# A change to a kernel

A Trainium2 kernel in raw Bass. Each change is traced through the code before it is run; then its result is given, and at the end why.

## The inputs

The reference program's inputs, by name, type and shape:

~~~text
L0_attn_x: float32 [8, 1024, 256]
L0_attn_w_down_q: float32 [128, 256]
L0_attn_w_down_kv: float32 [128, 256]
L0_attn_w_up_q: float32 [1024, 128]
L0_attn_w_up_k: float32 [1024, 128]
L0_attn_w_up_v: float32 [1024, 128]
L0_attn_w_out: float32 [256, 1024]
L0_attn_ln_scale: float32 [256]
L0_attn_ln_bias: float32 [256]
L0_ffn_gate_W: float32 [256, 8]
L0_ffn_W1: float32 [8, 256, 128]
L0_ffn_b1: float32 [8, 128]
L0_ffn_W2: float32 [8, 128, 256]
L0_ffn_b2: float32 [8, 256]
L0_ffn_Ws1: float32 [256, 128]
L0_ffn_bs1: float32 [128]
L0_ffn_Ws2: float32 [128, 256]
L0_ffn_bs2: float32 [256]
L0_ffn_route_scale: float32 []
~~~

## The kernel

This version passes the check below. Parts that the changes do not touch are left out, as marked.

~~~python
import concourse.bass as bass
from concourse import mybir
from contextlib import ExitStack
class Once:
    def __init__(self, eng):
        self.eng, self.seen = eng, {}
    def wait_ge(self, sem, value):
        if self.seen.get(sem.name, 0) < value:
            self.eng.wait_ge(sem, value)
            self.seen[sem.name] = value
class Signal:
    def __init__(self, sem, by=1, begun=0):
        self.sem, self.by, self.at, self.n = sem, by, {}, begun
    def expect(self, keys):
        for key in keys:
            self.n += self.by
            self.at[key if isinstance(key, tuple) else (key,)] = self.n
        return self
    def __call__(self, *key):
        return self.sem, self.at[key]
    def past(self, *key):
        return self.sem, self.at.get(key, 0)
# ... lines 23 to 25 left out
        self.before = {use: uses[i - n] if i >= n else None for i, use in enumerate(uses)}
def macaron_kernel(nc, a, out):
    fp32, fp32r, bf16 = mybir.dt.float32, mybir.dt.float32r, mybir.dt.bfloat16
    ALU, ACT, AX = mybir.AluOpType, mybir.ActivationFunctionType, mybir.AxisListType
    NB, S, D = 8, 1024, 256
    T = S // 128
    E, H = 8, 128
    NE = E + 1
    G = 2 * E + 1
    GK = 32 + G
    GF0 = 64
    NP = 8
    GP = 2
    NPT = 6
    NAT = 3
    NH = 4
    NX = 3
# ... lines 43 to 45 left out
    LAG = 3
# ... lines 47 to 49 left out
    x1 = nc.dram_tensor("x1", [NB * S, D], fp32, kind="Internal").ap()
    x2 = nc.dram_tensor("x2", [NB * S, D], fp32, kind="Internal").ap()
    ctx = ExitStack()
    X0 = ctx.enter_context(nc.sbuf_tensor("X0", [128, T, D], fp32))
    Y0 = ctx.enter_context(nc.sbuf_tensor("Y0", [128, T, D], fp32))
    XS = ctx.enter_context(nc.sbuf_tensor("XS", [128, T, D], fp32))
    ident = ctx.enter_context(nc.sbuf_tensor("ident", [128, 128], fp32))
# ... lines 57 to 67 stand in the diff
            def sig(name, by=1):
                before = counts.get(name)
                counts[name] = now = Signal(before.sem if before else ctx.enter_context(nc.semaphore("f" + name)), by,
                                            before.n if before else 0)
                return now
# ... lines 73 to 84 stand in the diff
            ST, MV, RS = sb("ST", [128, T, 6], fp32), sb("MV", [128, T, 2], fp32), sb("RS", [128, T], fp32)
            HALF = sb("HALF", [128, T], fp32)
            EG, SC = sb("EG", [128, T * E], fp32), sb("SC", [128, T, E], fp32)
            O1, O2 = sb("O1", [128, T, E], fp32), sb("O2", [128, T, E], fp32)
            EQ, S2 = sb("EQ", [128, T, E], fp32), sb("S2", [128, T, E], fp32)
# ... lines 90 to 100 left out
            PO = local.enter_context(nc.psum_tensor(tag + "PO", [128, 1024], fp32))
            PS = [local.enter_context(nc.psum_tensor(f"{tag}PS{i}", [128, 512], fp32)) for i in range(2)]
            PM = [local.enter_context(nc.psum_tensor(f"{tag}PM{i}", [128, 512], fp32)) for i in range(4)]
            units = [(b, t, e) for b in range(NB) for t in range(2) for e in range(NE)]
# ... lines 105 to 118 stand in the diff
            ready = first[-1:]
            for n in range(N + LAG):
# ... lines 121 to 132 left out
                if n >= LAG:
                    order.append(("down", n - LAG))
                order += ready[:1]
                ready = ready[1:]
            order = [step for step in order + ready if step]
# ... lines 138 to 148 stand in the diff
            normed = sig("normed").expect([s[1:3] for s in named("norm") if s[3] == 3])
            turned, high, low = (sig(x).expect([s[1:] for s in named("turn")]) for x in ("turned", "high", "low"))
# ... lines 151 to 159 left out
            added = sig("added").expect([(b, t, i) for b, t in halves for i in range(2)])
# ... lines 161 to 177 left out
            def tensor(pe):
                def take(ring, use):
                    if ring.before[use]:
                        pe.wait_ge(*freed(ring.before[use]))
                    return ring.of[use]
                for step in order:
                    name = step[0]
# ... lines 185 to 193 stand in the diff
                        ins.then_inc(turned.sem)
                    elif name == "logit":
                        _, b, t = step
# ... lines 197 to 204 stand in the diff
                        ins.then_inc(logits.sem)
                    elif name == "choose":
# ... lines 207 to 222 left out
                    elif name == "up":
# ... lines 224 to 228 left out
                        pe.wait_ge(*dve_w("w1"))
# ... lines 230 to 234 left out
                    elif name == "down":
                        n = step[1]
# ... lines 237 to 243 stand in the diff
                                before = units[n - 1]
                                pe.wait_ge(*added(before[0], before[1], i // 2))
                            pe.eng.matmul(o, GH[n % NH][:, tok], W2h[:, cols], start=e == 0 and i % 2 == 0, stop=False,
                                          skip_group_check=True)
                            pe.eng.matmul(o, GH[n % NH][:, tok], W2l[:, cols], start=False, stop=False, skip_group_check=True)
# ... lines 249 to 251 left out
                        if e == NE - 1:
                            pe.wait_ge(*gate_out(b, 1))
                            for i in range(4):
                                tok = slice(t * 512 + i * 128, t * 512 + (i + 1) * 128)
# ... lines 256 to 264 stand in the diff
                        act.wait_ge(*firsts(0))
# ... lines 266 to 274 stand in the diff
                        if b > 1:
                            act.wait_ge(*upped(last_unit[b - 2]))
                        act.eng.activation(XH[b % 2][:, c, t * 512:(t + 1) * 512], wides[wide.of[step]][:, :],
                                           ACT.Copy).then_inc(high.sem)
                    elif name == "logit":
                        _, b, t = step
                        act.wait_ge(*logits(b, t))
                        act.wait_ge(*lined.past(b - 1))
                        act.eng.activation(LT[:, t * 512:(t + 1) * 512], PM[narrow.of[step]][0:2 * E, :],
                                           ACT.Copy).then_inc(logit_out.sem)
                    elif name == "choose":
                        _, b = step
                        act.wait_ge(*lined(b))
                        act.wait_ge(*picked.past(b - 1))
# ... lines 289 to 312 left out
            def vector(dve):
# ... lines 314 to 321 left out
                for step in order:
# ... lines 323 to 328 left out
                    elif name in ("stats", "spread", "norm"):
# ... lines 330 to 348 left out
                        else:
# ... lines 350 to 354 left out
                            else:
                                dve.wait_ge(*turned(NB - 1, 1, 1))
# ... lines 357 to 359 left out
                            if i == 3:
                                ins.then_inc(normed.sem)
                    elif name == "turn":
# ... lines 363 to 365 left out
                        dve.eng.tensor_tensor(XL[b % 2][:, c, sl], wides[wide.of[step]][:, :], XH[b % 2][:, c, sl],
                                              ALU.subtract).then_inc(low.sem)
                    elif name == "pick":
                        _, b, i = step
# ... lines 370 to 376 stand in the diff
                        elif i in (1, 3):
                            scores, best = (SC, M1) if i == 1 else (S2, M2)
                            if i == 3:
                                then(dve.eng.scalar_tensor_tensor(out=S2[:, :, :], in0=O1[:, :, :], scalar=-BIG,
                                                                  in1=SC[:, :, :], op0=ALU.mult, op1=ALU.add))
# ... lines 382 to 407 left out
                    elif name == "gate":
                        n = step[1]
                        b, t, e = units[n]
                        if e < E:
                            dve.wait_ge(*acted(n))
                            dve.wait_ge(*spread[t][e](b))
                            dve.wait_ge(*low_h.past(n - NH))
                            dve.eng.tensor_tensor(GF32[n % NH][:, :], HB[n % NH][:, :], GB[t][:, e, :],
                                                  ALU.mult).then_inc(gated.sem)
                    elif name == "down":
                        n = step[1]
                        b, t, e = units[n]
                        if e == NE - 1:
                            for i in range(2):
                                x = XB[b % NX][:, 4 * t + 2 * i:4 * t + 2 * i + 2, :]
                                o = PO[:, 2 * i * D:(2 * i + 2) * D].rearrange("p (i d) -> p i d", d=D)
                                dve.wait_ge(*biased(b, t, 2 * i + 1))
                                dve.eng.scalar_tensor_tensor(out=x, in0=o, scalar=0.5, in1=x, op0=ALU.mult,
                                                             op1=ALU.add).then_inc(added.sem)
# ... lines 427 to 441 stand in the diff
                        _, b, r, _ = step
                        pool.wait_ge(*means(b, r))
                        pool.eng.tensor_scalar(RS[:, :], MV[:, :, 1], EPS, None, ALU.add).then_inc(scales.sem)
# ... lines 445 to 456 stand in the diff
                        pool.wait_ge(*downed.past(n - NH))
                        pool.eng.tensor_tensor(GL[n % NH][:, :], GF32[n % NH][:, :], GH[n % NH][:, :],
                                               ALU.subtract).then_inc(low_h.sem)
            def sync(sp):
# ... lines 461 to 473 stand in the diff
                    name = step[0]
                    if name == "gates":
                        _, b = step
# ... lines 477 to 483 stand in the diff
                            sp.eng.dma_start(GD[b % 2][:, sl], GR[b % 2][GF0:GF0 + E, sl]).then_inc(landed[t].sem, 16)
# ... lines 485 to 492 left out
                    elif name == "down":
                        b, t, e = units[step[1]]
                        if t == 1 and e == NE - 1:
                            sp.wait_ge(*added(b, 1, 1))
                            sp.eng.dma_start(rows(dst, b), XB[b % NX][:, :, :]).then_inc(stored[b % NX].sem, 16)
                            if b + NX < NB:
                                load(b + NX)
                    elif name == "next":
                        for x, source in ((lns, "ln"), (WD[0], "wdq"), (WD[1], "wdkv"), (WU[0], "wq"), (WU[1], "wk")):
                            sp.eng.dma_start(x[:, :], a[source]).then_inc(ahead.sem, 16)
# ... lines 503 to 512 stand in the diff
            def _(eng):
# ... lines 514 to 521 left out
            def _(eng):
                gpsimd(Once(eng))
# ... lines 524 to 530 stand in the diff
            def sig(name, by=1):
                return Signal(ctx.enter_context(nc.semaphore("at" + name)), by)
            WV, WO = sb("WV", [128, S], fp32), sb("WO", [128, NP * D], fp32)
            COS, SIN = sb("COS", [128, S], fp32), sb("SIN", [128, S], fp32)
            ones = sb("ones", [128, 64], fp32)
# ... lines 536 to 547 left out
            PT = [sb(f"PT{i}", [128, 2, 512], fp32) for i in range(NPT)]
            R, VT = R + [PT[1][:, h, :] for h in range(2)], VT + [PT[2][:, h, :] for h in range(2)]
            ACC = [sb(f"ACC{i}", [128, 2, 512], fp32) for i in range(3)]
            RSUM, RQ = [sb(f"RSUM{i}", [128, S], fp32) for i in range(2)], sb("RQ", [128, 2, 16], fp32)
            RI = sb("RI", [128, 16], fp32)
            RD = [nc.dram_tensor(f"atRD{i}", [2, S], fp32, kind="Internal").ap() for i in range(2)]
            AT = sb("AT", [128, NAT, S], fp32)
# ... lines 555 to 558 left out
            PS = [local.enter_context(nc.psum_tensor(f"atPS{i}", [128, 2, 512], fp32)) for i in range(3)]
            OT = local.enter_context(nc.psum_tensor("atOT", [128, 512], fp32))
            HI = [slice(0, 64), slice(64, 128)]
            NN = NB * NP
            PER = 8
            begin, early, late, end = {}, {}, {}, {}
            def at(table, m, period, *steps):
                table.setdefault(PER * (m - 1) + period, []).extend(steps)
            TURNS = [(-21, late), (-20, late), (-17, early), (-17, late), (-9, early), (-9, late), (-8, early), (-8, late)]
            for m in range(NN):
# ... lines 569 to 589 left out
                at(end, m, 1, ("qlow", m))
                at(early, m, 6, ("value", m, 1))
                for t in range(2):
                    at(begin, m, 5 + 4 * t, ("minus", m, t))
# ... lines 594 to 603 stand in the diff
                if p == NP - 1:
                    for u, period in enumerate((25, 26, 28, 30)):
                        at(end, m, period, ("store", b, u))
                        if b + 2 < NB:
# ... lines 608 to 614 left out
            order = []
            for g in range(-PER * 2 - 2, PER * NN + 3 * PER):
# ... lines 617 to 620 left out
                attends = [("attend", n1, r1 // 4, 2 * (r1 % 4) + i) for i in range(2)] if 0 <= n1 < NN else []
                m, q = divmod(g - 1, PER)
                mosts = [("most", m + 1, q, i) for i in range(2)] if 0 <= m + 1 < NN else []
# ... lines 624 to 630 stand in the diff
                return 2 if j % 4 == 3 else j % 2
            SEQ = {(0, 0): 0, (1, 0): 1, (1, 1): 2, (0, 1): 3}
# ... lines 633 to 642 left out
            loaded = [sig(f"ld{u}", 16).expect(range(1, NB)) for u in range(4)]
            stored = [sig(f"st{u}", 16).expect(range(NB)) for u in range(4)]
            made = sig("made").expect(range(2))
            stats, means = (sig(x).expect(events("spread")) for x in ("stats", "means"))
            scales = sig("scales").expect([(b, k) for b, in events("spread") for k in range(11 if b < NB else 4)])
            normed = sig("normed").expect(events("spread"))
# ... lines 649 to 659 left out
            row, row_out = sig("row").expect(halves), sig("rowo").expect(halves)
# ... lines 661 to 663 left out
            score, grown = (sig(x).expect(events("score")) for x in ("score", "grown"))
            attended, attend_out = sig("attended").expect(events("attend")), sig("attendo").expect(halves)
            gathered = sig("gathered").expect(events("gather"))
# ... lines 667 to 672 stand in the diff
                return n - n % GP + GP - 1
            def acc(n, t, half):
                return (2 * (2 * n + t) + half) % 3
            def summed_before(n, t, half):
                use = 2 * (2 * n + t) + half - 3
# ... lines 678 to 681 left out
            others = [s for s in order if s[0] in ("turn", "latent", "raise", "value", "row", "sum", "outward")]
            first = others[:12]
# ... lines 684 to 696 stand in the diff
                    before = other_before.get(use)
                    if before:
                        pe.wait_ge(*FREED[before[0]](*before[1:]))
                def take(use):
                    before = ring.before[use]
                    if before:
                        pe.wait_ge(*(grown if before[0] == "score" else most_out)(*before[1:]))
# ... lines 704 to 707 left out
                for step in order:
# ... lines 709 to 738 left out
                    elif name == "value":
# ... lines 740 to 744 left out
                        for i in range(4):
                            for c in range(2):
                                tok = (4 * t + i) * 128 + 64 * c
# ... lines 748 to 780 left out
                    elif name == "attend":
                        _, n, t, j = step
                        pe.wait_ge(*value_out(n, j // 4))
                        if j == 0 and (n or t):
                            pe.wait_ge(*(attend_out(n, 0) if t else attend_out(n - 1, 1)))
                        pe.wait_ge(*grown(n, t, j))
                        k = (2 * n + t) * T + j
                        for h in range(2):
                            ins = pe.eng.matmul(PO[HI[h], :], V[n % 2][:, j, HI[h]], PT[k % NPT][:, h, :],
                                                start=j == 0, stop=j == T - 1)
                        ins.then_inc(attended.sem)
# ... lines 792 to 799 stand in the diff
                                ins = pe.eng.matmul(OT[part, :], ones[:, 0:32], ACC[acc(n, t, half)][:, h, :], start=True, stop=True,
                                                    tile_position=(0, 64 * h + 32 * half))
                        ins.then_inc(summed.sem)
                    elif name == "outward":
# ... lines 804 to 816 stand in the diff
            def scalar(act):
                for step in order:
                    name = step[0]
                    if name == "norm":
                        _, b, k = step
                        X = X0 if b == NB else XB[b % 2]
                        act.wait_ge(*scales(b, 10 if b < NB else 3))
                        act.wait_ge(*turned(b - 1, 1, 1))
                        one, two = (slice(x * T + k, x * T + k + 1) for x in range(2))
# ... lines 826 to 828 left out
                        if k == T - 1:
                            ins.then_inc(normed.sem)
# ... lines 831 to 862 left out
                    elif name == "fill" and filler(step[3]) < 2:
# ... lines 864 to 867 left out
                        act.eng.activation(PS[ring.of[("score", n, t, j)]][:, :, :], SH[t][:, :, :], ACT.Copy).then_inc(filled[filler(j)].sem)
                    elif name == "score":
# ... lines 870 to 872 left out
                        if before:
                            act.wait_ge(*attended(*before))
                            act.wait_ge(*gathered(before[0], before[1], before[2] if before[2] % 4 else before[2] + 1))
                        k = (2 * n + t) * T + j
                        act.eng.activation(PT[k % NPT][:, :, :], PS[ring.of[step]][:, :, :], ACT.Exp, scale=SCALE).then_inc(grown.sem)
                    elif name == "attend":
                        _, n, t, j = step
                        if j == T - 1:
                            act.wait_ge(*attended(n, t, j))
# ... lines 882 to 888 stand in the diff
                        act.eng.activation(RSUM[n % 2][:, t * 512:(t + 1) * 512], OT[:, :], ACT.Copy).then_inc(sum_out.sem)
            def vector(dve):
                for step in order:
                    name = step[0]
                    if name == "stats":
                        _, b, i = step
                        X = X0 if b == NB else XB[b % 2]
                        dve.wait_ge(*(fetched(0) if b == NB else loaded[i](b)))
# ... lines 897 to 928 left out
                    elif name == "qlow":
# ... lines 930 to 932 left out
                        dve.eng.tensor_tensor(QL[n % 2][:, :], U[:, 0, :], QH[n % 2][:, :], ALU.subtract).then_inc(qlow.sem)
                    elif name == "most":
                        _, n, q, t = step
                        dve.wait_ge(*most(n, q, t))
                        dve.wait_ge(*minus.past(n - 1, q // 4))
                        dve.eng.tensor_reduce(NM[:, q // 4, :, q % 4, t], PS[ring.of[step]][:, :, :], AX.X, ALU.max, negate=True).then_inc(most_out.sem)
                    elif name == "fill" and filler(step[3]) == 2:
# ... lines 940 to 942 left out
                        dve.wait_ge(*(grown if before[0] == "score" else most_out)(*before[1:]))
                        dve.eng.tensor_copy(PS[ring.of[("score", n, t, j)]][:, :, :], SH[t][:, :, :]).then_inc(filled[2].sem)
                    elif name == "minus":
                        _, n, t = step
# ... lines 947 to 952 stand in the diff
                        dve.wait_ge(*lines.past(n - 1))
                        dve.eng.tensor_reduce(RI[:, :], RQ[:, :, :].rearrange("p h i -> p i h"), AX.X, ALU.add,
                                              negate=False).then_inc(inverse.sem)
                        dve.wait_ge(inverse.sem, inverse(n)[1] - 1)
                        dve.eng.reciprocal(RI[:, :], RI[:, :]).then_inc(inverse.sem)
                    elif name == "outward":
# ... lines 959 to 961 left out
                        dve.wait_ge(*outward(n, u))
                        if b:
# ... lines 964 to 970 stand in the diff
                pool.wait_ge(*made(1))
                for step in order:
                    name = step[0]
                    if name == "spread":
                        _, b = step
                        one, two = slice(0, T), slice(T, 2 * T)
# ... lines 977 to 981 left out
                        pool.wait_ge(*normed.past(b - 1))
# ... lines 983 to 1014 left out
                    elif name == "gather":
                        _, n, t, j = step
                        k = (2 * n + t) * T + j
                        pool.wait_ge(*grown(n, t, j))
                        total = ACC[acc(n, t, j // 4)]
                        pool.wait_ge(*summed_before(n, t, j // 4))
                        if j % 4 > 1:
                            pool.wait_ge(*gathered(n, t, j - 1))
                        begun = PT[(k - 1) % NPT] if j % 4 == 1 else total
                        pool.eng.tensor_tensor(total[:, :, :], begun[:, :, :], PT[k % NPT][:, :, :], ALU.add).then_inc(gathered.sem)
            def sync(sp):
                def load(b, u):
                    some = slice(2 * u, 2 * u + 2)
                    sp.wait_ge(*stored[u].past(b - 2))
                    sp.eng.dma_start(XB[b % 2][:, some, :], rows(src, b)[:, some, :]).then_inc(loaded[u].sem, 16)
                for x, name in ((COS, "cos"), (SIN, "sin")):
# ... lines 1031 to 1037 stand in the diff
                    name = step[0]
                    if name == "raise":
# ... lines 1040 to 1046 left out
                    elif name == "row":
                        _, n, t = step
                        sp.wait_ge(*row_out(n, t))
                        sp.wait_ge(*shift[t].past(n - 2))
# ... lines 1051 to 1074 left out
                    elif name == "broadcast":
                        _, n = step
                        sp.wait_ge(*lines(n))
                        for h in range(2):
                            sp.eng.dma_start(RSUM[n % 2][HI[h], :], RD[n % 2][h:h + 1, :].broadcast_to([64, S])).then_inc(broadcast.sem, 16)
                    elif name == "store":
                        _, b, u = step
                        some = slice(2 * u, 2 * u + 2)
                        sp.wait_ge(*added(NP * b + NP - 1, u))
                        sp.eng.dma_start(rows(dst, b)[:, some, :], XB[b % 2][:, some, :]).then_inc(stored[u].sem, 16)
                    elif name == "load":
                        _, b, u = step
                        load(b, u)
                    elif name == "next":
# ... lines 1089 to 1100 stand in the diff
    cos = np.concatenate([np.cos(freqs), np.cos(freqs)], -1)[:, ::2]
    sin = np.concatenate([np.sin(freqs), np.sin(freqs)], -1)[:, ::2]
# ... lines 1103 to 1105 left out
def kernel(**inputs):
# ... lines 1107 to 1114 left out
    sel = np.concatenate([np.eye(8), np.eye(8)]).astype(np.float32)
    def chunks(w):
        return w.reshape(-1, 128, w.shape[1]).transpose(1, 0, 2).reshape(128, -1)
    w1 = np.concatenate([f["W1"], f["Ws1"][None]])
    w2 = np.concatenate([f["W2"], f["Ws2"][None]])
    b2 = np.concatenate([f["b2"], f["b2"], f["bs2"][None]])
# ... lines 1121 to 1152 left out
~~~

## The check

Each version is built for the chip and then run in the instruction-level simulator with its race detector on. The run must end, and the outputs must be finite and agree with the reference within bounds. A version can fail by a data race, a semaphore race, a deadlock, NaN or inf, wrong values, a read of memory that it has not written, or a refusal by the build. The simulator fills memory that was never written with NaN and refuses most reads of bytes that still belong to an earlier tile.

## Change 1, to the kernel above

~~~diff
--- before.py
+++ after.py
@@ -57,11 +57,15 @@
     lns = ctx.enter_context(nc.sbuf_tensor("lns", [128, 4], fp32))
     WD = [ctx.enter_context(nc.sbuf_tensor(x, [128, 2 * 128], fp32)) for x in ("WDq", "WDkv")]
     WU = [ctx.enter_context(nc.sbuf_tensor(x, [128, S], fp32)) for x in ("WQ", "WK")]
+    gWp = ctx.enter_context(nc.sbuf_tensor("gWp", [128, 2, 128], fp32r))
+    b2s = ctx.enter_context(nc.sbuf_tensor("b2s", [GK, D], fp32r))
+    sel, desc = (ctx.enter_context(nc.sbuf_tensor(x, [n, E], fp32)) for x, n in (("sel", 2 * E), ("desc", 128)))
+    rsc, b1 = (ctx.enter_context(nc.sbuf_tensor(x, [128, n], fp32)) for x, n in (("rsc", 1), ("b1", NE)))
     ahead = Signal(ctx.enter_context(nc.semaphore("ahead")), 16).expect(range(5))
     def once():
         return [("stats", i) for i in range(4)] + [("spread", 0), None, None] + [("norm", i) for i in range(4)]
     counts = {}
-    def ffn(tag, src, dst, first_done, norms_after):
+    def ffn(tag, src, dst, second, held):
         with ExitStack() as local:
             def sb(name, shape, dt):
                 return local.enter_context(nc.sbuf_tensor(tag + name, shape, dt))
@@ -73,12 +77,10 @@
             W2h, W2l = sb("W2h", [128, NE * D], fp32r), sb("W2l", [128, NE * D], fp32r)
             W1h, W1l = sb("W1h", [128, NE, 2, H], fp32r), sb("W1l", [128, NE, 2, H], fp32r)
             gWf = sb("gWf", [128, 2 * E], fp32)
-            gWp, LT = sb("gWp", [128, 2, 128], fp32r), sb("LT", [2 * E, S], fp32)
+            LT = sb("LT", [2 * E, S], fp32)
             GB = [sb(f"GB{i}", [128, E, 512], fp32) for i in range(2)]
             W1f, W2f = (g[:, :, :].rearrange("p e n -> p (e n)")[:, 0:NE * 2 * H] for g in GB)
-            b1, b2f, b2s = sb("b1", [128, NE], fp32), sb("b2f", [GK, D], fp32), sb("b2s", [GK, D], fp32r)
-            rsc, desc = sb("rsc", [128, 1], fp32), sb("desc", [128, E], fp32)
-            sel = sb("sel", [2 * E, E], fp32)
+            b2f = sb("b2f", [GK, D], fp32)
             XB = [X0, XS, sb("XB2", [128, T, D], fp32)]
             XH = [sb(f"XH{i}", [128, 2, S], fp32r) for i in range(2)]
             XL = [sb(f"XL{i}", [128, 2, S], fp32r) for i in range(2)]
@@ -105,14 +107,14 @@
             N = len(units)
             last_unit = {b: 18 * b + 17 for b in range(NB)}
             def prepare(b):
-                normed = [s and (s[0], b, 0, s[1]) for s in once()] if b or not first_done else []
+                normed = [s and (s[0], b, 0, s[1]) for s in once()] if b or not second else []
                 picks = [("pick", b, i) for i in range(8)]
                 return (normed + [None] + [("turn", b, t, c) for t in range(2) for c in range(2)] + [None]
                         + [("logit", b, t) for t in range(2)] + [None, ("choose", b)] + picks
                         + [None] * 4 + [("gates", b)])
             def after():
                 again = [s and (s[0], NB, r, s[1]) for r in range(2) for s in once()]
-                return [None] * (2 * LAG + 2) + [("next", 0), None, None] + again if norms_after else []
+                return [None] * (2 * LAG + 2) + [("next", 0), None, None] + again if not second else []
             order, first = [], prepare(0)
             k = first.index(("turn", 0, 1, 1)) + 1
             order += first[:k] + [("w1",)] + first[k:-1] + [("w2",)] + [("up", n) for n in range(AHEAD)]
@@ -138,11 +140,14 @@
             def named(*names):
                 return [step for step in order if step[0] in names]
             batches, halves = [(b,) for b in range(NB)], [(b, t) for b in range(NB) for t in range(2)]
-            loaded = [sig(f"ld{i}", 16).expect([(b,) for b in range(i, NB, NX) if b or not first_done]) for i in range(NX)]
+            loaded = [sig(f"ld{i}", 16).expect([(b,) for b in range(i, NB, NX) if b or not second]) for i in range(NX)]
             stored = [sig(f"st{i}", 16).expect([(b,) for b in range(i, NB, NX)]) for i in range(NX)]
-            small, firsts, seconds = sig("w0", 16).expect(range(6)), sig("w1", 16).expect(range(1)), sig("w2", 16).expect(range(2))
-            pool_w = sig("wp").expect(["half", "zero", "zeros", "one", "ones", "gate", "w2", "b2"])
-            act_w, dve_w = sig("wa").expect(["gate", "w1", "w2", "b2"]), sig("wd").expect(["w1"])
+            small, firsts = sig("w0", 16).expect(range(0 if second else 6)), sig("w1", 16).expect(range(1))
+            seconds = sig("w2", 16).expect(["w2"] if second else ["b2", "w2"])
+            pool_w = sig("wp").expect(["half", "zeros", "one", "ones", "w2"] if second else
+                                      ["half", "zero", "zeros", "one", "ones", "gate", "b2", "w2"])
+            act_w = sig("wa").expect(["w1", "w2"] if second else ["gate", "w1", "b2", "w2"])
+            dve_w = sig("wd").expect(["w1"])
             stats = sig("stats").expect([s[1:3] for s in named("spread")])
             means = sig("means").expect([s[1:3] for s in named("spread")])
             scales = sig("scales", 2).expect([s[1:3] for s in named("spread")])
@@ -185,9 +190,9 @@
                     if name == "turn":
                         _, b, t, c = step
                         bank = wides[take(wide, step)]
-                        if b or not first_done:
+                        if b or not second:
                             pe.wait_ge(*normed(b, 0))
-                        pe.wait_ge(*small(5))
+                        pe.wait_ge(*small.past(5))
                         for i in range(4):
                             ins = pe.eng.transpose(bank[:, i * 128:(i + 1) * 128],
                                                    Y0[:, 4 * t + i, c * 128:(c + 1) * 128], ident[:, :])
@@ -197,8 +202,8 @@
                         sl = slice(t * 512, (t + 1) * 512)
                         bank = PM[take(narrow, step)]
                         pe.wait_ge(*low(b, 1, 1))
-                        pe.wait_ge(*act_w("gate"))
-                        pe.wait_ge(*pool_w("gate"))
+                        pe.wait_ge(*act_w.past("gate"))
+                        pe.wait_ge(*pool_w.past("gate"))
                         for c in range(2):
                             pe.eng.matmul(bank[:, :], gWp[:, c, :], XH[b % 2][:, c, sl], start=c == 0, stop=False)
                             ins = pe.eng.matmul(bank[:, :], gWp[:, c, :], XL[b % 2][:, c, sl], start=False, stop=c == 1)
@@ -237,7 +242,7 @@
                         b, t, e = units[n]
                         cols = slice(e * D, (e + 1) * D)
                         pe.wait_ge(*low_h(n))
-                        pe.wait_ge(*pool_w("b2"))
+                        pe.wait_ge(*pool_w("w2"))
                         for i in range(4):
                             o, tok = PO[:, i * D:(i + 1) * D], slice(i * 128, (i + 1) * 128)
                             if n and e == 0 and i % 2 == 0:
@@ -256,9 +261,10 @@
                                 pe.eng.matmul(PO[:, i * D:(i + 1) * D], GT[b % 2][:, tok], b2s[:, :], start=False,
                                               stop=True, skip_group_check=True).then_inc(biased.sem)
             def scalar(act):
-                act.wait_ge(*small(5))
-                act.wait_ge(*pool_w("zero"))
-                act.eng.activation(gWp[:, :, 0:E], gWf[:, :].rearrange("p (c e) -> p c e", c=2), ACT.Copy).then_inc(act_w.sem)
+                if not second:
+                    act.wait_ge(*small(5))
+                    act.wait_ge(*pool_w("zero"))
+                    act.eng.activation(gWp[:, :, 0:E], gWf[:, :].rearrange("p (c e) -> p c e", c=2), ACT.Copy).then_inc(act_w.sem)
                 for step in order:
                     name = step[0]
                     if name == "w1":
@@ -266,9 +272,10 @@
                         act.eng.activation(W1h[:, :, :, :], W1f.rearrange("p (e c n) -> p e c n", e=NE, c=2),
                                            ACT.Copy).then_inc(act_w.sem)
                     elif name == "w2":
-                        act.wait_ge(*seconds(1))
+                        act.wait_ge(*seconds("w2"))
+                        if not second:
+                            act.eng.activation(b2s[:, :], b2f[:, :], ACT.Copy).then_inc(act_w.sem)
                         act.eng.activation(W2h[:, :], W2f, ACT.Copy).then_inc(act_w.sem)
-                        act.eng.activation(b2s[:, :], b2f[:, :], ACT.Copy).then_inc(act_w.sem)
                     elif name == "turn":
                         _, b, t, c = step
                         act.wait_ge(*turned(b, t, c))
@@ -370,7 +377,7 @@
                         if i == 0:
                             dve.wait_ge(*sigm(b))
                             dve.wait_ge(*gate_t.past(b - 1, 1))
-                            dve.wait_ge(*small(5))
+                            dve.wait_ge(*small.past(5))
                             then(dve.eng.tensor_scalar(EG[:, :], EG[:, :], 1.0, None, ALU.add))
                             then(dve.eng.reciprocal(SC[:, :, :], EG[:, :].rearrange("p (t e) -> p t e", e=E)))
                             then(dve.eng.tensor_scalar(SC[:, :, :], SC[:, :, :], rsc[:, 0:1], None, ALU.mult))
@@ -427,15 +434,17 @@
             def gpsimd(pool):
                 pool.eng.memset(HALF[:, :], -0.5).then_inc(pool_w.sem)
                 pool.wait_ge(*pool_w("half"))
-                pool.eng.memset(gWp[:, :, :].bitcast(fp32), 0.0).then_inc(pool_w.sem)
+                if not second:
+                    pool.eng.memset(gWp[:, :, :].bitcast(fp32), 0.0).then_inc(pool_w.sem)
                 pool.eng.memset(G2[:, :, :].bitcast(fp32), 0.0).then_inc(pool_w.sem)
                 pool.wait_ge(*pool_w("zeros"))
                 for i in (G - 1, GK - 1):
                     pool.eng.memset(G2[:, :, i:i + 1].bitcast(fp32), 1.0).then_inc(pool_w.sem)
-                pool.wait_ge(*small(5))
-                pool.wait_ge(*act_w("gate"))
-                pool.eng.tensor_tensor(gWp[:, :, E:2 * E], gWf[:, :].rearrange("p (c e) -> p c e", c=2), gWp[:, :, 0:E],
-                                       ALU.subtract).then_inc(pool_w.sem)
+                if not second:
+                    pool.wait_ge(*small(5))
+                    pool.wait_ge(*act_w("gate"))
+                    pool.eng.tensor_tensor(gWp[:, :, E:2 * E], gWf[:, :].rearrange("p (c e) -> p c e", c=2), gWp[:, :, 0:E],
+                                           ALU.subtract).then_inc(pool_w.sem)
                 for step in order:
                     name = step[0]
                     if name == "spread":
@@ -445,12 +454,12 @@
                         pool.wait_ge(scales.sem, scales(b, r)[1] - 1)
                         pool.eng.tensor_tensor(RS[:, :], RS[:, :], HALF[:, :], ALU.pow).then_inc(scales.sem)
                     elif name == "w2":
-                        pool.wait_ge(*act_w("b2"))
-                        pool.wait_ge(*seconds(1))
+                        pool.wait_ge(*act_w("w2"))
+                        pool.wait_ge(*seconds("w2"))
+                        if not second:
+                            pool.eng.tensor_tensor(b2s[32:GK, :], b2f[32:GK, :], b2s[32:GK, :], ALU.subtract).then_inc(pool_w.sem)
                         pool.eng.tensor_tensor(W2l[:, :], W2f, W2h[:, :], ALU.subtract).then_inc(pool_w.sem)
                         pool.wait_ge(*pool_w("w2"))
-                        pool.eng.tensor_tensor(b2s[32:GK, :], b2f[32:GK, :], b2s[32:GK, :], ALU.subtract).then_inc(pool_w.sem)
-                        pool.wait_ge(*pool_w("b2"))
                     elif name == "split":
                         n = step[1]
                         pool.wait_ge(*high_h(n))
@@ -461,13 +470,16 @@
                 def load(b):
                     sp.wait_ge(*stored[b % NX].past(b - NX))
                     sp.eng.dma_start(XB[b % NX][:, :, :], rows(src, b)).then_inc(loaded[b % NX].sem, 16)
-                if not first_done:
+                if not second:
                     load(0)
-                for x, name in ((ident, "ident"), (gWf, "gate"), (sel, "sel"), (rsc, "rs"), (desc, "desc"), (b1, "b1")):
-                    sp.eng.dma_start(x[:, :], a[name]).then_inc(small.sem, 16)
+                    for x, name in ((ident, "ident"), (gWf, "gate"), (sel, "sel"), (rsc, "rs"), (desc, "desc"), (b1, "b1")):
+                        sp.eng.dma_start(x[:, :], a[name]).then_inc(small.sem, 16)
                 sp.eng.dma_start(W1f, a["W1"]).then_inc(firsts.sem, 16)
+                if not second:
+                    sp.eng.dma_start(b2f[:, :], a["b2"]).then_inc(seconds.sem, 16)
                 sp.eng.dma_start(W2f, a["W2"]).then_inc(seconds.sem, 16)
-                sp.eng.dma_start(b2f[:, :], a["b2"]).then_inc(seconds.sem, 16)
+                for sem, count in held:
+                    sp.wait_ge(sem, count)
                 for b in range(1, NX):
                     load(b)
                 for step in order:
@@ -477,7 +489,7 @@
                         for t in range(2):
                             sl = slice(t * 512, (t + 1) * 512)
                             if b == 0:
-                                sp.wait_ge(*(pool_w("b2") if t else dve_w("w1")))
+                                sp.wait_ge(*(pool_w("w2") if t else dve_w("w1")))
                             sp.wait_ge(gate_out.sem, gate_out(b, t)[1] - 1)
                             for e in range(E):
                                 sp.wait_ge(*spread[t][e].past(b - 2))
@@ -503,10 +515,10 @@
                         sp.wait_ge(*stored[0](0))
                         sp.wait_ge(*stored[(NB - 2) % NX](NB - 2))
                         sp.eng.dma_start(X0[:, :, :], rows(dst, 0)).then_inc(fetched.sem, 16)
-                for b in range(NB - NX, NB - 1 if norms_after else NB):
+                for b in range(NB - NX, NB - 1 if not second else NB):
                     sp.wait_ge(*stored[b % NX](b))
             launch(tensor, scalar, vector, gpsimd, sync)
-            return stored[(NB - 1) % NX](NB - 1)
+            return [stored[(NB - 1) % NX](NB - 1)]
     def launch(tensor, scalar, vector, gpsimd, sync):
         with nc.Block() as block:
             @block.tensor
@@ -524,7 +536,7 @@
             @block.sync
             def _(eng):
                 sync(Once(eng))
-    def attention(src, dst, last_stored):
+    def attention(src, dst, held):
         with ExitStack() as local:
             def sb(name, shape, dt):
                 return local.enter_context(nc.sbuf_tensor("at" + name, shape, dt))
@@ -594,10 +606,11 @@
                     at(late, m, 5 + 4 * t, ("row", m, t))
                     at(end, m, 6 + 4 * t, ("shift", m, t))
                     at(late, m, 14 + 4 * t, ("sum", m, t))
-                at(end, m, 19, ("invert", m))
-                at(end, m, 20, ("inverse", m))
-                at(end, m, 21, ("broadcast", m))
-                at(begin, m, 23, ("divide", m, 0), ("divide", m, 1))
+                if m < NN - 1:
+                    at(end, m, 19, ("invert", m))
+                    at(end, m, 20, ("inverse", m))
+                    at(end, m, 21, ("broadcast", m))
+                    at(begin, m, 23, ("divide", m, 0), ("divide", m, 1))
                 if p % GP == GP - 1:
                     for u, (period, table) in enumerate([(24, early), (24, late), (27, late), (28, late)]):
                         at(table, m, period, ("outward", m, u))
@@ -624,7 +637,7 @@
                 n2, r2 = divmod(g + 1, PER)
                 fills = [("fill", n2, r2 // 4, 2 * (r2 % 4) + i) for i in range(2)] if 0 <= n2 < NN else []
                 order += begin.get(g, []) + scores + mosts + early.get(g, []) + fills + attends
-                order += [("gather",) + s[1:] for s in attends if s[3] % 4] + late.get(g, []) + end.get(g, [])
+                order += [("gather",) + s[1:] for s in attends if s[3] % 4 and s[1:3] + (s[3] // 4,) != (NN - 1, 1, 1)] + late.get(g, []) + end.get(g, [])
             def events(*names):
                 return [step[1:] for step in order if step[0] in names]
             def filler(j):
@@ -667,6 +680,7 @@
             summed, sum_out = sig("sum").expect(halves), sig("sumo").expect(halves)
             columns, inverse, lines = sig("columns", 64).expect(heads), sig("inverse", 2).expect(heads), sig("lines", 32).expect(heads)
             broadcast = sig("broadcast", 32).expect(heads)
+            ended = sig("ended").expect([(t, x) for t in range(2) for x in ("inverse", "divided")])
             divided = sig("divided").expect(halves)
             outward, added = (sig(x).expect(events("outward")) for x in ("outward", "added"))
             def group(n):
@@ -684,13 +698,16 @@
             assert [s[0] for s in first] == ["turn"] * 4 + ["latent"] * 4 + ["raise"] * 4
             room = {use: PS[i // 2 % 3][:, i % 2, :] for i, use in enumerate(first)}
             other_before = dict(zip(first[6:], first))
-            other_before.update(zip(others[13:], others[12:]))
+            other_before.update(zip(others[13:-4], others[12:]))
+            room.update({use: PS[i // 2][:, i % 2, :] for i, use in enumerate(others[-4:])})
+            assert others[-4:] == [("outward", NN - 1, u) for u in range(4)]
             def place(use):
                 return room.get(use, OT[:, :])
             def buffer(b, t):
                 return PT[0] if (b, t) == (0, 1) else HT
             FREED = {"turn": hidden, "latent": latent_out, "raise": cosine, "value": value_out,
-                     "row": row_out, "sum": sum_out, "outward": added}
+                     "row": row_out, "outward": added,
+                     "sum": lambda n, t: sum_out(n, t) if n < NN - 1 else ended(t, "inverse")}
             ring = Banks(3, [s for s in order if s[0] in ("score", "most")])
             def tensor(pe):
                 def free(use):
@@ -792,8 +809,19 @@
                     elif name == "sum":
                         _, n, t = step
                         free(step)
+                        pe.wait_ge(*made(1))
+                        if n == NN - 1:
+                            pe.wait_ge(*gathered(n, t, 3 if t else T - 1))
+                            parts = [ACC[acc(n, t, half)] for half in range(2 - t)]
+                            if t:
+                                pe.wait_ge(*grown(n, t, T - 1))
+                                parts += [PT[((2 * n + t) * T + j) % NPT] for j in range(4, T)]
+                            for x, part in enumerate(parts):
+                                for h in range(2):
+                                    ins = pe.eng.matmul(OT[HI[h], :], ones[:, :], part[:, h, :], start=x == 0, stop=x == len(parts) - 1)
+                            ins.then_inc(summed.sem)
+                            continue
                         pe.wait_ge(*gathered(n, t, T - 1))
-                        pe.wait_ge(*made(1))
                         for h in range(2):
                             for half in range(2):
                                 part = slice(64 * h + 32 * half, 64 * h + 32 * half + 32)
@@ -804,13 +832,18 @@
                         _, n, u = step
                         p = n % NP
                         free(step)
-                        pe.wait_ge(*divided(n, u // 2))
+                        if n < NN - 1:
+                            pe.wait_ge(*divided(n, u // 2))
+                        else:
+                            pe.wait_ge(*grown(n, 1, T - 1))
+                            pe.wait_ge(*divided(n - 1, u // 2))
+                            pe.wait_ge(*ended(u // 2, "divided"))
                         pe.wait_ge(*outs(1))
                         for i in range(2):
                             for q in range(GP):
                                 for c in range(2):
                                     tok = (2 * u + i) * 128 + 64 * c
-                                    ins = pe.eng.matmul(OT[HI[c], i * D:(i + 1) * D], AT[:, (n - GP + 1 + q) % NAT, tok:tok + 64],
+                                    ins = pe.eng.matmul(place(step)[HI[c], i * D:(i + 1) * D], AT[:, (n - GP + 1 + q) % NAT, tok:tok + 64],
                                                         WO[:, (p - GP + 1 + q) * D:(p - GP + 2 + q) * D],
                                                         start=q == 0, stop=q == GP - 1)
                         ins.then_inc(outward.sem)
@@ -882,7 +915,7 @@
                             if n >= NAT:
                                 act.wait_ge(*outward(group(n - NAT), 3))
                             act.eng.activation(AT[:, n % NAT, t * 512:(t + 1) * 512], PO[:, :], ACT.Copy).then_inc(attend_out.sem)
-                    elif name == "sum":
+                    elif name == "sum" and step[1] < NN - 1:
                         _, n, t = step
                         act.wait_ge(*summed(n, t))
                         act.wait_ge(*divided.past(n - 2, t))
@@ -947,6 +980,15 @@
                         dve.wait_ge(*most_out(n, 4 * t + 3, 1))
                         dve.wait_ge(*row.past(n - 1, t))
                         dve.eng.tensor_reduce(MC[:, t, :, :], NM[:, t, :, :, :], AX.X, ALU.min, negate=False).then_inc(minus.sem)
+                    elif name == "sum" and step[1] == NN - 1:
+                        _, n, t = step
+                        sums, o = (x[:, t * 512:(t + 1) * 512] for x in (RSUM[n % 2], AT[:, n % NAT, :]))
+                        dve.wait_ge(*summed(n, t))
+                        dve.wait_ge(*divided(n - 2, t))
+                        dve.eng.reciprocal(sums, OT[:, :]).then_inc(ended.sem)
+                        dve.wait_ge(*ended(t, "inverse"))
+                        dve.wait_ge(*attend_out(n, t))
+                        dve.eng.tensor_tensor(o, o, sums, ALU.mult).then_inc(ended.sem)
                     elif name == "inverse":
                         _, n = step
                         dve.wait_ge(*columns(n))
@@ -964,7 +1006,7 @@
                             dve.wait_ge(*normed(b))
                         if n % NP >= GP:
                             dve.wait_ge(*added(n - GP, u))
-                        dve.eng.tensor_tensor(x, x, OT[:, :].rearrange("p (i d) -> p i d", d=D), ALU.add).then_inc(added.sem)
+                        dve.eng.tensor_tensor(x, x, place(step).rearrange("p (i d) -> p i d", d=D), ALU.add).then_inc(added.sem)
             def gpsimd(pool):
                 pool.eng.memset(HALF[:, :], -0.5).then_inc(made.sem)
                 pool.eng.memset(ones[:, :], 1.0).then_inc(made.sem)
@@ -1031,7 +1073,8 @@
                     sp.eng.dma_start(x[:, :], a[name]).then_inc(ups.sem, 16)
                 for x, name in ((WV, "wv"), (WO, "wo")):
                     sp.eng.dma_start(x[:, :], a[name]).then_inc(outs.sem, 16)
-                sp.wait_ge(*last_stored)
+                for sem, count in held:
+                    sp.wait_ge(sem, count)
                 for u in range(4):
                     load(1, u)
                 for step in order:
@@ -1089,12 +1132,11 @@
                         for u in range(4):
                             sp.wait_ge(*stored[u](NB - 2))
                         sp.eng.dma_start(X0[:, :, :], rows(dst, 0)).then_inc(fetched.sem, 16)
-                for u in range(4):
-                    sp.wait_ge(*stored[u](NB - 1))
             launch(tensor, scalar, vector, gpsimd, sync)
-    last_stored = ffn("f1", a["x"], x1, False, True)
-    attention(x1, x2, last_stored)
-    ffn("f2", x2, out, True, False)
+            return [stored[u](NB - 1) for u in range(4)]
+    held = ffn("f1", a["x"], x1, False, [])
+    held = attention(x1, x2, held)
+    ffn("f2", x2, out, True, held)
 def _tables(np):
     inv = 1.0 / 10000.0 ** (np.arange(0, 64, 2, dtype=np.float32) / 64)
     freqs = np.outer(np.arange(1024, dtype=np.float32), inv)
~~~

### Trace

1. Hunks in order.
- a. `gWp`, `b2s`, `sel`, `desc`, `rsc`, `b1` move to the outer `ctx`; `ffn` takes `second, held`.
- b. Local allocations of those six go.
- c. `first_done` and `norms_after` become `second`.
- d. Key lists of `small`, `seconds`, `pool_w`, `act_w` depend on `second`; "b2" now precedes "w2".
- e. PE waits: `small.past(5)`, `.past("gate")`, `pool_w("w2")`.
- f. ACT, DVE, Pool: gate and b2 set-up only when not `second`.
- g. SP: small loads skipped in f2, `held` waits, return of a list.
- h. Attention: no invert to divide for m = 63; gathers (63,1,5..7) dropped; new signal `ended`.
- i. The last four "outward" steps write `PS[0]`, `PS[1]`; `FREED["sum"]` changes.
- j. New PE and DVE "sum" for n = 63; final `stored` waits move into f2.

2. Counts in f1. Pool increments in order: HALF, gWp zero, G2 zero, two ones, gate, b2s, W2l: 8, matching the 8 keys. ACT: gate, w1, b2s, W2h: 4, matching. `seconds`: "b2" is 16, "w2" is 32, and every printed wait is `seconds("w2")`, the full count of both DMAs. Pool's `act_w("w2")` = 4 follows both ACT writes. PE's `pool_w("w2")` = 8 needs both Pool subtracts complete.

3. Counts in f2. The semaphores continue from f1. `pool_w` starts at 8: HALF 9, G2 10, ones 11 and 12, W2l 13, matching five keys. `act_w` is 5, 6. `seconds("w2")` = 48 with one DMA. `past` of a missing key gives 0, and `Once` emits nothing for `0 < 0`. Any left-out line calling `small(5)` in f2 would raise a key error; lines 207 to 222, 224 to 228, 230 to 234 and 289 to 312 are not printed.

4. Persistent tiles. f1 writes `gWp` (memset, copy, subtract), `b2s` (whole copy, then rows 32:49) and DMAs the other four under the outer names. f2 only reads them, an entire attention block later. `ident` already lives in `ctx`. SBUF growth during attention is 1024 + 1024 + 32 + 32 + 4 + 36 bytes, about 2.1 KiB per partition; the total cannot be formed from the printed lines.

5. Does f2 read x2 batch 7 before it is stored? SP waits the four `held` values ahead of `load(1)`, and later loads issue behind them on SP. Closed by `for sem, count in held: sp.wait_ge(sem, count)`.

6. Do outstanding stores lose their source? The batch-7 stores read attention's `XB[1]`, SBUF that f2's local tiles may reuse. Before the change SP waited for them at the end of attention. Among the writes in f2 with no path through `held`: the DMAs into `W1f` and `W2f` (GB[0], GB[1], bytes 0 to 9215 of each), issued above the `held` loop; Pool's memsets of `HALF` and `G2`; ACT's `W1h`, `W2h`; `W1l`, `W2l`; and the "turn" writes to `XH[0]`, `XL[0]` for batch 0, which in f2 skip `normed`. The Trainium skill (DMA: Bandwidth & Descriptors) states that only the full completion count means a DMA has finished, and that issue order on one queue orders nothing.

7. Addresses, assuming allocation in order from one base. f2: W2h 0–9216, W2l –18432, W1h –27648, W1l –36864, gWf –36928, LT –41024, GB0 –57408, GB1 –73792, b2f –74816, XB2 –83008, XH[0] –91200, XH[1] –99392, XL[0] –107584. Attention: WV 4096, WO 8192, COS 4096, SIN 4096, ones 256, ending at 20736. Attention's `XB` is defined in lines 536 to 547, which are left out. If `XB[1]` is local and lies in roughly 20736–66600, it overlaps an early write of f2. The outer `XS` exists, f2 uses `XB = [X0, XS, ...]`, and f2's `XB[1]` load sits just behind the `held` waits. Should attention's `XB[1]` be `XS`, that wait covers it. In f1, batch 7 is slot 7 % 3 = 1, `XS`, which is the store left in flight there. The printed lines do not decide this; it stays an open risk.

8. PE "sum" for n = 63. t = 0: parts are `ACC[acc]` = 252 % 3 = 0 and 253 % 3 = 1, guarded by `gathered(63,0,7)`. t = 1: `ACC[254 % 3 = 2]` under `gathered(63,1,3)`, plus PT with k = 1016 + j, j = 4..7: slots 0, 1, 2, 3 (1020 % 6 = 0), guarded by `grown(63,1,7)`, and no score follows. `ones` is [128, 64], so the output is 64 partitions by 512, one bank. The two groups interleave in `OT` on partitions 0:64 and 64:128. The Trainium skill (PSUM — Partial Sum Buffer) says groups in different quadrants of a bank are independent, so each `start` clears only its own bits. The result is the full key sum for head h on all 64 of its partitions, the layout the broadcast produced.

9. Dropped gathers. ACT's score wait uses `gathered` of the step six earlier: the last is k = 1017, j = 1, still present. `summed_before` for (63,1,0) points to use 251, an ordinary sum.

10. Bank `OT`. `others[13:-4]` chains each use to its predecessor up to the last sum. Period numbers: sum(63,0) at 496 + 14 = 510, sum(63,1) at 514; the last earlier outward (61,3) at 480 + 28 = 508. So sum(63,1) frees on `ended(0,"inverse")`, and sum(63,0) on its predecessor. ACT skips the n = 63 copy, leaving DVE the only reader. `sum_out` keys for 63 are never incremented, and the lambda avoids them.

11. DVE sum. `ended` counts: (0,inverse) 1, (0,divided) 2, (1,inverse) 3, (1,divided) 4, in issue order. The write to `RSUM[1]` waits `divided(61,t)`, which follows that buffer's broadcast. The multiply waits for its own reciprocal and for `attend_out(63,t)`. One PSUM input, fp32 SBUF output: legal. Cycle test: attend (63,0,7) precedes period 510, since gathers sit before `late` and the old sum needed `gathered(n,t,7)` there. `divided(61,t)` is at 503. No wait points forward.

12. Last outwards at 520, 520, 523, 524. They write `PS[0][:,0]`, `PS[0][:,1]`, `PS[1][:,0]`, `PS[1][:,1]`: four separate banks, with no `free` wait. Last readers: ACT's Exp, covered by `grown(63,1,7)`; the "most" reduces precede through minus, row, shift, fill and score; DVE's fills precede the scores. The second operand: `AT` slot 62 % 3 = 2 under `divided(62,u//2)`, divide at 511, and slot 0 under `ended(u//2,"divided")`. DVE adds the same `place(step)` after `outward(n,u)`.

13. `columns`, `inverse`, `lines`, `broadcast`, `divided` keep keys for 63 that are never reached; printed waits use n − 1 or n − 2 only. Attention's `stored` semaphores are in `ctx` and survive into f2.

14. Weighing. Counts, PSUM groups and waits close on printed lines. The riskiest access is the batch-7 store from `XB[1]` in flight while f2 starts; for the x2 reads and f2's `XS` load the `held` loop closes it, and an overlap with early f2 writes is not shown by any printed line. The forecast is a pass, with a data race as the alternative.

Verdict before the run: it passes the check (chance of passing: 62 in 100).

### Result

The version failed with a data race.

~~~text
RaceCondition: Serialization hazard (Pool instruction with Q7 core 0 reading SBUF partitions 32-47 then Pool instruction with Q7 core 2 reading SBUF partitions 32-47): the earlier instruction is Pool instruction #14 and engine Pool is only synchronized with Pool instructions through #13 when the current instruction issues; two Q7 cores both reading, or both writing, the same 16 SBUF partitions at the same time can corrupt data and hang the Pool engine (seen on trn2 hardware). Make the Pool engine wait for the earlier instruction's completion before it issues the current one.
Earlier instruction:
I-5684 :  PL TensorTensor wait:S[fw2]>=32 out=[dt.float32r@b2s_set+8192:[[256, 17], [1, 256]]] in=[dt.float32@f1b2f_set+8192:[[256, 17], [1, 256]], dt.float32r@b2s_set+8192:[[256, 17], [1, 256]]] op=AluOpType.subtract  update:S[fwp]++1
Current instruction:
I-5685 :  PL TensorTensor out=[dt.float32r@f1W2l_set:[[2304, 128], [1, 2304]]] in=[dt.float32@f1GB1_set:[[4096, 128], [1, 2304]], dt.float32r@f1W2h_set:[[2304, 128], [1, 2304]]] op=AluOpType.subtract  update:S[fwp]++1
~~~

## Trying a fix

The message pairs two neighbouring Pool subtracts of f1's "w2" step. I-5684 reads `b2s` and `b2f` from partition 32 over 17 partitions, as `b2s[32:GK, :]` with GK = 49 says, so Q7 core 0 takes 32-47. I-5685 starts `W2l` at partition 0, where core 2 takes 32-47. Pool is synchronized only through #13, and the first subtract is #14. Before the change, `W2l` came first and `pool.wait_ge(*pool_w("w2"))` stood between the two. The change put the `b2s` subtract ahead and left that wait behind both. The repair must make Pool wait for `pool_w("b2")`, which is 7: HALF, gWp, G2, two ones, gate, b2. Inside `if not second` it keeps the new order and avoids the key that f2 lacks. No other printed Pool compute instruction starts off partition 0.

~~~diff
--- before.py
+++ after.py
@@ -459,4 +459,5 @@
                         if not second:
                             pool.eng.tensor_tensor(b2s[32:GK, :], b2f[32:GK, :], b2s[32:GK, :], ALU.subtract).then_inc(pool_w.sem)
+                            pool.wait_ge(*pool_w("b2"))
                         pool.eng.tensor_tensor(W2l[:, :], W2f, W2h[:, :], ALU.subtract).then_inc(pool_w.sem)
                         pool.wait_ge(*pool_w("w2"))
~~~

The wait for 7 sits between the subtracts, and all seven increments are issued before it, so it closes the pair without a deadlock; `Once` has seen at most 3 in the printed lines. Counts and space stay the same. The remaining risk is a fault that this early stop hid: the batch-7 stores in flight when f2 starts. Attention's `XB[1]` is likely `XS`, which the `held` loop covers, so a pass is the likelier outcome. Chance of passing: 84 in 100.

The patched version passed the check.

The pass confirms that the added wait closes the reported pair and that the check finds no later fault; the patched version was not run on a chip. The patch cures the fault and keeps the whole change, giving up only the overlap of the two Pool subtracts in f1. The forecast's "likely `XS`" is a guess at left-out lines, and the pass does not prove it.

## Why change 1 failed

The rule comes from the message: two Q7 cores must not both read, or both write, the same 16 partitions at once, even in different tensors. The Trainium skill (GPSIMD Engine Reference) agrees that consecutive Pool instructions are no barrier between cores. A completion wait between the subtracts protected them before the change. On trn2 such a meeting has been seen to corrupt data and hang the engine; whether it occurs depends on timing.

The trace in hindsight. Step 2 visited this place and only counted: "gate, b2s, W2l: 8, matching the 8 keys" and "PE's `pool_w("w2")` = 8 needs both Pool subtracts complete." The counts are right, but a count says nothing of the order between the two subtracts. The diff shows subtract, wait, subtract, wait becoming subtract, subtract, wait, and after it no printed line of the failing version waits on `pool_w("b2")`. Step 1 folded the hunk into "gate and b2 set-up only when not `second`" and listed no lost wait, and step 14's statement that the waits "close on printed lines" was false.

Step 13's "printed waits use n − 1 or n − 2 only" is also false as written, since `dve.wait_ge(*columns(n))` and `sp.wait_ge(*lines(n))` use n; it does no harm, because those steps are no longer made for m = 63. Step 6 is also false where it says that issue order on one queue "orders nothing": within one queue of one DMA engine a later packet's write comes after an earlier packet's read. Nothing is ordered across engines, over which a DMA's packets may be spread. The risk of steps 6 and 7, batch-7 stores in flight as f2 starts, was left as it was by the patched version, and the check reported nothing there.

To carry over. When a change reorders or regroups Pool instructions in raw Bass, list every pair, adjacent or not, in which both read or both write the same partitions through different Q7 cores because their operands start at different partitions. Check that a wait for the earlier one's completion still stands before the later one, even when their tensors are unrelated. A signal key that keeps its increment but loses every wait may mark such a place; `act_w`'s "b2" also lost its wait here, harmlessly, because the later count of "w2" covers it.
